# A change to a kernel

A Trainium2 kernel in raw Bass. Each change is traced through the code before it is run; then its result is given, and at the end why.

## The inputs

From the reference program:

~~~python
kernel_name = 'mk_prb_d1_jaxref_r4_a3a1dd'
~~~

The reference program's inputs, by name, type and shape:

~~~text
L0_attn_x: float32 [2, 2048, 256]
L0_attn_Wqk_t: float32 [256, 256]
L0_attn_Wv_t: float32 [256, 256]
L0_attn_Wo_t: float32 [256, 256]
L0_attn_tau_t: float32 [16, 1, 1]
L0_attn_Wqk_c: float32 [256, 256]
L0_attn_Wv_c: float32 [256, 256]
L0_attn_Wo_c: float32 [256, 256]
L0_attn_tau_c: float32 [8, 1, 1]
L0_attn_ln1_w: float32 [256]
L0_attn_ln1_b: float32 [256]
L0_attn_ln2_w: float32 [256]
L0_attn_ln2_b: float32 [256]
L0_attn_gamma1: float32 [256]
L0_attn_gamma2: float32 [256]
L0_ffn_router_W: float32 [256, 8]
L0_ffn_router_b: float32 [8]
L0_ffn_W1: float32 [8, 256, 1024]
L0_ffn_b1: float32 [8, 1024]
L0_ffn_W2: float32 [8, 1024, 256]
L0_ffn_b2: float32 [8, 256]
~~~

## The kernel

This version passes the check below. Parts that the changes do not touch are left out, as marked.

~~~python
from contextlib import ExitStack
import numpy as np
import concourse.bass as bass
from concourse import mybir
F32 = mybir.dt.float32
F32R = mybir.dt.float32r
I32 = mybir.dt.int32
U32 = mybir.dt.uint32
ALU = mybir.AluOpType
ACT = mybir.ActivationFunctionType
AX = mybir.AxisListType
P = 128
EPS = 1e-5
def at_least(eng, sem, value):
    if isinstance(value, int) and value <= 0:
        return
    eng.wait_ge(sem, value)
def apart(eng):
    eng.nop(nofuse=True)
def build(nc, x, Wqk_t, Wv_t, Wo_t, tau_t, Wqk_c, Wv_c, Wo_c, tau_c, ln1_w, ln1_b, ln2_w, ln2_b,
          gamma1, gamma2, router_W, router_b, W1, b1, W2, b2, out):
    NB, S, D = x.shape
    H = tau_t.shape[0]
    CH = tau_c.shape[0]
    DH = D // H
    CD = D // CH
    NE, _, F = W1.shape
    KC = D // P
    FC = F // P
    TOK = NB * S
    TILES = TOK // P
    TB = S // P
    GT = 4
    GROUPS = TILES // GT
    GN = GT * P
    GB = GROUPS // NB
    HC = P // DH
    SLOT_TILES = (TOK - NE) // P + NE
    VW = DH + 1
    NCHUNK = S // 512
    QK_SCALE = 1.0 / float(np.sqrt(DH))
    CQ_SCALE = 1.0 / float(np.sqrt(S))
    xt = x.rearrange("b (t p) d -> p (b t) d", p=P)
    outt = out.rearrange("b (t p) d -> p (b t) d", p=P)
    q_parts = nc.dram_tensor("q_parts", [2, NB * D, S], F32).ap()
    w_parts = nc.dram_tensor("w_parts", [2, NB * H, S], F32).ap()
    x_slots = nc.dram_tensor("x_slots", [SLOT_TILES * P, D], F32).ap()
    y_slots = nc.dram_tensor("y_slots", [SLOT_TILES * P, D], F32).ap()
    xn_rows = nc.dram_tensor("xn_rows", [P, TILES, D], F32).ap()
    a_turned = nc.dram_tensor("a_turned", [NB * D, S], F32).ap()
    b1_cols = nc.dram_tensor("b1_cols", [NE, P, FC], F32).ap()
    with ExitStack() as ctx:
        def sb(name, shape, dt=F32):
            return ctx.enter_context(nc.sbuf_tensor(name, shape, dt))
        def sem(name):
            return ctx.enter_context(nc.semaphore(name))
        ps = ctx.enter_context(nc.psum_tensor("ps", [P, 8, 512], F32))
        XNW = sb("XNW", [P, 3 * 2 * KC * F])
# ... lines 59 to 71 stand in the diff
        wvcT = sb("wvcT", [P, KC, D])
        l1w = sb("l1w", [P, KC])
        l1b = sb("l1b", [P, KC])
        l2w = sb("l2w", [P, D])
        l2b = sb("l2b", [P, D])
        g1r = sb("g1r", [P, D])
        g2r = sb("g2r", [P, D])
        tau_e = sb("tau_e", [P, NB * H])
        tauc = sb("tauc", [P, KC])
        tau_x = sb("tau_x", [1, NB * H * TB // 4])
        ones = sb("ones", [P, P])
        blockones = sb("blockones", [P, P])
        diag = sb("diag", [P, CD])
        gate = sb("gate", [P, TILES])
        pos_u = sb("pos_u", [P, TILES], U32)
        emap = sb("emap", [1, SLOT_TILES], I32)
        nhalf = sb("nhalf", [P, 2, GT])
        mv1 = sb("mv1", [P, 2, GT, 2])
        st1 = sb("st1", [P, 2, GT, 6])
        vv = sb("vv", [P, 2, 2, GT])
        ve1 = vv[:, :, 0]
        rs1 = sb("rs1", [P, 2, GT])
        rs_all = sb("rs_all", [P, 2, TILES])
        nmr = sb("nmr", [P, 2, GT])
        bq = sb("bq", [P, KC])
        bv = sb("bv", [P, D])
        bv_heads = bv[:, :].rearrange("p (h d) -> p h d", h=H)
        xg = sb("xg", [P, 2, GT, D])
        mid = ctx.enter_context(ExitStack())
        stat = mid.enter_context(nc.sbuf_tensor("stat", [P, 2, S], F32R))
        mov = mid.enter_context(nc.sbuf_tensor("mov", [P, 2, S // 2], F32R))
# ... lines 103 to 105 left out
            def take(shape, dt=F32):
                n = int(np.prod(shape))
                words = n if dt == F32 else n // 2
                v = area[:, at[0]:at[0] + words]
                at[0] += words
                assert at[0] <= area.shape[1], at[0]
                if dt != F32:
                    v = v.bitcast(dt)
                if len(shape) > 1:
                    names = "abcdef"[:len(shape)]
                    v = v.rearrange("p (" + " ".join(names) + ") -> p " + " ".join(names),
                                    **{k: s for k, s in zip(names, shape)})
                return v
            return take
        DEEP = 4
        probs = views(shared[:, :])([DEEP, S])
        take = views(shared[:, :])
        xng = take([2, GT, D])
        zg = take([2, GT, D])
        zT = take([2, KC, GN])
        l1bw = take([KC, P])
        rinv = take([TILES])
        qp = views(XN_REST)([2, 2, KC, GN])
        take = views(XN_REST[:, 2 * KC * GN:])
        wqk_raw = take([KC, D])
# ... lines 131 to 137 stand in the diff
        b2s = take([3, D])
        take = views(work[:, :])
        Vh = take([2, TB, VW])
        lent = take([2 * 2 * GN])
        wp = views(lent)([2, 2, GN])
        take_b = views(lent)
        o_rows = take_b([512])
        o_cols = take_b([512])
        hT = take_b([FC, P])
        rec = take([TB])
        big = take([2 * S])
        take_b = views(big)
        qf = take_b([KC, GN])
        sq = take_b([KC, GN])
        qr = take_b([KC, GN])
        wf = take_b([GN])
        wr = take_b([GN])
        spare = take([3 * GN])
        take_b = views(spare)
        lg = take_b([TILES, NE])
        ex = take_b([TILES, NE])
        mask = take_b([TILES, NE])
        cnt = take_b([TILES, NE])
        cum = take_b([TILES, NE])
# ... lines 162 to 168 stand in the diff
        s8i = take([NE]).bitcast(I32)
        io_i = take([SLOT_TILES]).bitcast(I32)
        io_k = take([SLOT_TILES])
        ek = take([SLOT_TILES, NE])
        ek1 = take([SLOT_TILES])
        io_e = take([NE])
        io_ei = take([NE]).bitcast(I32)
        b1row = take([P])
        b1T = take([NE * FC])
        xload = [sem("x_loaded0"), sem("x_loaded1")]
        const_loaded = sem("const_loaded")
        weights_loaded = sem("weights_loaded")
        late_loaded = sem("late_loaded")
        turned_loaded = sem("turned_loaded")
        pool_step = sem("pool_step")
        stats1_step = sem("stats1_step")
        shift_spread = sem("shift_spread")
        shifts_ready = sem("shifts_ready")
        shifts_taken = sem("shifts_taken")
        weights_scaled = sem("weights_scaled")
        neg_mean_ready = sem("neg_mean_ready")
        rinv_step = sem("rinv_step")
        w_rest_ready = sem("w_rest_ready")
        w_upper_ready = sem("w_upper_ready")
        rest_ready = sem("rest_ready")
        q2_ready = sem("q2_ready")
        dve_route_step = sem("dve_route_step")
        consts_made = sem("consts_made")
        zero_made = sem("zero_made")
        slots_zeroed = sem("slots_zeroed")
        var1_ready = sem("var1_ready")
        rstd1_ready = sem("rstd1_ready")
        xn_ready = sem("xn_ready")
        z_ready = sem("z_ready")
# ... lines 203 to 209 stand in the diff
        q_taken = sem("q_taken")
        q_split = sem("q_split")
        v_ready = sem("v_ready")
        v_taken = sem("v_taken")
        w_ready = sem("w_ready")
        w_taken = sem("w_taken")
        w_split = sem("w_split")
        q_stored = [sem("q_stored0"), sem("q_stored1")]
        w_stored = [sem("w_stored0"), sem("w_stored1")]
        b1_turned = sem("b1_turned")
        b1_copied = sem("b1_copied")
        b1_stored = sem("b1_stored")
        lg_ready = sem("lg_ready")
        routed = sem("routed")
        logits_shifted = sem("logits_shifted")
        logits_exp = sem("logits_exp")
        mask_ready = sem("mask_ready")
        ranks_ready = sem("ranks_ready")
        iota_rows = sem("iota_rows")
        rows_set = sem("rows_set")
# ... lines 230 to 240 left out
        def fill_stack(sp, i, hh):
            r0 = i * 2 * DH + hh * DH
            w = w_parts[:, bass.ds(i * 2 + hh, 1), :].rearrange("c h n -> (c h) n")
            for r in range(2):
                at = r * HALF
                for k, part in enumerate((0, 0, 1)):
                    sp.dma_start(stat_raw[at + k * DH:at + (k + 1) * DH, hh], q_parts[part, bass.ds(r0, DH), :]
                                 ).then_inc(stack_loaded[hh], 16)
                for k, part in enumerate((0, 1, 0)):
                    sp.dma_start(mov_raw[at + k * DH:at + (k + 1) * DH, hh].rearrange("d (k n) -> d k n", k=2),
                                 q_parts[part, bass.ds(r0, DH), :].rearrange("d (k r n) -> d r k n", r=2, k=2)[:, r]
# ... lines 252 to 255 left out
        def keep(G, par):
            nc.sync.wait_ge(xn_ready, G + 1)
            nc.sync.dma_start(XN[:, bass.ds(G * GT, GT), :], xng[:, par]).then_inc(xn_kept[par], 16)
            nc.sync.dma_start(xn_rows[:, bass.ds(G * GT, GT), :], xng[:, par]).then_inc(xn_kept[par], 16)
        def store_q(G, par):
            b, tok = G // GB, (G % GB) * GN
            nc.sync.wait_ge(q_split, G + 1)
            for part in range(2):
                nc.sync.dma_start(q_parts[part, bass.ds(b * D, D), bass.ds(tok, GN)]
                     .rearrange("(c p) n -> p c n", p=P), qp[:, par, part]).then_inc(q_stored[par], 16)
        def store_w(G, par):
            b, tok = G // GB, (G % GB) * GN
            nc.sync.wait_ge(w_split, G + 1)
            for c in range(KC):
                nc.sync.dma_start(w_parts[:, bass.ds(b * H + c * HC, HC), bass.ds(tok, GN)].rearrange("c h n -> h c n"),
                     wp[32 * c:32 * c + HC, par]).then_inc(w_stored[par], 16)
        def split_q(G, par):
            nc.vector.wait_ge(q_taken, 2 * G + 2)
            at_least(nc.vector, q_stored[par], 2 * 16 * (G // 2))
            nc.vector.scalar_tensor_tensor(qr, qf, SPLIT, qf, ALU.mult, ALU.subtract).then_inc(rest_ready, 1)
            nc.vector.wait_ge(rest_ready, G + 1)
            nc.vector.scalar_tensor_tensor(qp[:, par, 0], qf, SPLIT, qr, ALU.mult, ALU.subtract
                                   ).then_inc(q2_ready, 1)
            nc.vector.wait_ge(q2_ready, G + 1)
            nc.vector.tensor_tensor(qp[:, par, 1], qf, qp[:, par, 0], ALU.subtract).then_inc(q_split, 1)
        def split_w(G, par):
            rows = slice(0, 64)
            w = wp[rows, par]
            nc.vector.wait_ge(w_taken, G + 1)
            at_least(nc.vector, w_stored[par], 2 * 16 * (G // 2))
            nc.vector.scalar_tensor_tensor(wr[rows], wf[rows], SPLIT, wf[rows], ALU.mult, ALU.subtract
                                   ).then_inc(w_rest_ready, 1)
            nc.vector.wait_ge(w_rest_ready, G + 1)
            nc.vector.scalar_tensor_tensor(w[:, 0], wf[rows], SPLIT, wr[rows], ALU.mult, ALU.subtract
                                   ).then_inc(w_upper_ready, 1)
            nc.vector.wait_ge(w_upper_ready, G + 1)
            nc.vector.tensor_tensor(w[:, 1], wf[rows], w[:, 0], ALU.subtract).then_inc(w_split, 1)
        def fill_v(i, hh):
            head = 2 * i + hh
            nc.gpsimd.tensor_tensor(Vh[:, hh, :, 0:DH], V[:, bass.ds(head // H, 1), :, bass.ds(head % H, 1)]
# ... lines 296 to 301 stand in the diff
        with nc.Block() as block:
            @block.sync
            def _(sp):
                def load_x(G, par):
                    at_least(sp, xn_ready, G - 1)
                    at_least(sp, z_ready, G - 1)
                    sp.dma_start(xg[:, par], xt[:, bass.ds(G * GT, GT), :]).then_inc(xload[par], 16)
                load_x(0, 0)
                load_x(1, 1)
                def weight(dst, src):
                    sp.dma_start(dst, src).then_inc(weights_loaded, 16)
                def const(dst, src):
                    sp.dma_start(dst, src).then_inc(const_loaded, 16)
                weight(wqk_raw, Wqk_t.rearrange("(c p) n -> p c n", p=P))
                for c in range(KC):
                    weight(l1w[:, c:c + 1], ln1_w[c * P:(c + 1) * P].rearrange("(p a) -> p a", a=1))
                weight(wv_raw, Wv_t.rearrange("(c p) n -> p c n", p=P))
                for c in range(KC):
                    const(l1b[:, c:c + 1], ln1_b[c * P:(c + 1) * P].rearrange("(p a) -> p a", a=1))
                const(rw, router_W.rearrange("(c p) e -> p c e", p=P))
                const(rb, router_b.partition_broadcast(P))
                for b in range(NB):
                    const(tau_e[:, b * H:(b + 1) * H], tau_t.rearrange("h a b -> (h a b)").partition_broadcast(P))
# ... lines 325 to 330 left out
                sp.dma_start(b1row[0:NE * FC], b1.rearrange("e (c p) -> (e c) p", p=P)).then_inc(turned_loaded, 16)
# ... lines 332 to 337 left out
                for at in (AUX, HALF + AUX):
                    sp.dma_start(stat_raw[at:at + 2].rearrange("p a (k n) -> p (a k) n", n=P),
                                 ones[0:2, :].unsqueeze(1).broadcast_to([2, 2 * S // P, P])).then_inc(rows_set, 16)
                    sp.dma_start(mov_raw[at + 2:at + 4].rearrange("p a (k n) -> p (a k) n", n=P),
                                 ones[0:2, :].unsqueeze(1).broadcast_to([2, S // P, P])).then_inc(rows_set, 16)
                with sp.Fori(1, GB // 2) as it:
                    for par in range(2):
                        middle(2 * it + par, par)
                middle(GB, 0)
                keep(GB + 1, 1)
                load_x(GB + 3, 1)
                store_w(GB - 1, 1)
                sp.wait_ge(q_stored[0], 2 * 16 * GB // 2)
                sp.wait_ge(q_stored[1], 2 * 16 * GB // 2)
                for par in range(2):
                    sp.wait_ge(w_stored[par], 2 * 16 * GB // 2)
                sp.wait_ge(rows_set, 16 * 4)
                fill_stack(sp, 0, 0)
                store_q(GB, 0)
# ... lines 357 to 361 left out
            def _(pool):
# ... lines 363 to 367 left out
                nc.gpsimd.memset(sel[:, 0:HC], -0.5)
                nc.gpsimd.memset(sel[:, HC:], 0.0)
# ... lines 370 to 377 left out
                nc.gpsimd.affine_select(out=sel[:, 0:HC], in_=sel[:, 0:HC], compare_op=ALU.is_ge, fill=0.0,
# ... lines 379 to 381 left out
                                        compare_op=ALU.is_ge, fill=0.0, base=0, pattern=[[-CD, P // CD], [0, CD]],
                                        channel_multiplier=1).then_inc(pool_step, 1)
                pool.wait_ge(pool_step, 2)
                nc.gpsimd.affine_select(out=sel[:, 0:HC], in_=sel[:, 0:HC], compare_op=ALU.is_ge, fill=0.0,
                                        base=DH - 1, pattern=[[DH, HC]], channel_multiplier=-1)
                nc.gpsimd.affine_select(out=blockones[:, :].rearrange("p (a b) -> p a b", b=CD),
                                        in_=blockones[:, :].rearrange("p (a b) -> p a b", b=CD),
                                        compare_op=ALU.is_ge, fill=0.0, base=CD - 1, pattern=[[CD, P // CD], [0, CD]],
                                        channel_multiplier=-1)
                nc.gpsimd.tensor_copy(io_k[0:1], io_i[0:1]).then_inc(consts_made, 1)
                nc.gpsimd.iota(io_ei, pattern=[[1, NE]], base=0, channel_multiplier=0).then_inc(pool_step, 1)
                pool.wait_ge(pool_step, 3)
                nc.gpsimd.tensor_copy(io_e, io_ei).then_inc(iota_rows, 1)
                def rstd(G, par):
                    pool.wait_ge(var1_ready, G + 1)
                    nc.gpsimd.tensor_tensor(rs_all[:, :, bass.ds(G * GT, GT)], vv[:, par], nhalf[:, :, :], ALU.pow
                                            ).then_inc(rstd1_ready, 1)
                rstd(0, 0)
                rstd(1, 1)
                with pool.Fori(1, GROUPS // 2) as it:
# ... lines 402 to 408 stand in the diff
            def _(dve):
                def stats_x(G, par):
                    def step(n):
                        dve.wait_ge(stats1_step, G * 2 + n)
                        apart(dve)
                    dve.wait_ge(xload[par], 16 * (G // 2) + 16)
                    apart(dve)
                    for t in range(GT):
                        last = nc.vector.bn_stats(st1[:, par, t], xg[:, par, t])
                    last.then_inc(stats1_step, 1)
                    step(1)
                    for t in range(GT):
                        last = nc.vector.bn_aggr(mv1[:, par, t], st1[:, par, t])
                    last.then_inc(stats1_step, 1)
                    step(2)
                    nc.vector.tensor_scalar(vv[:, par, 0], mv1[:, par, :, 1], EPS, None, ALU.add)
                    nc.vector.tensor_scalar(vv[:, par, 1], mv1[:, par, :, 1], 1.0 + EPS, EPS * EPS,
                                            ALU.mult, ALU.add).then_inc(var1_ready, 1)
                def make_z(G, par):
                    dve.wait_ge(rstd1_ready, G + 1)
                    at_least(dve, xn_ready, G - 1)
                    nc.vector.scalar_tensor_tensor(nmr[:, par], mv1[:, par, :, 0], -1.0,
                                                   rs_all[:, 0, bass.ds(G * GT, GT)], ALU.mult, ALU.mult
                                                   ).then_inc(neg_mean_ready, 1)
                    at_least(dve, tr_ready, 2 * (G - 1))
                    for t in range(GT):
                        last = nc.vector.tensor_scalar(zg[:, par, t], xg[:, par, t], mv1[:, par, t, 0:1],
                                                       rs_all[:, 1, bass.ds(G * GT + t, 1)], ALU.subtract, ALU.mult)
# ... lines 437 to 440 left out
                        stats_x(G + 1, 1 - par)
                    if not first:
                        split_q(G - 1, 1 - par)
                    if not isinstance(G, int) or G >= 2:
                        split_w(G - 2, par)
                stats_x(0, 0)
                group(0, 0, first=True)
                dve.wait_ge(const_loaded, 16 * N_CONST)
                nc.vector.tensor_scalar(tau_e[:, :], tau_e[:, :], 2.0 * QK_SCALE, None, ALU.mult).then_inc(scales_made, 1)
                dve.wait_ge(scales_made, 1)
                nc.vector.tensor_copy(tau_x[:, :].rearrange("p (h k) -> p h k", k=TB // 4),
                                      tau_e[0:1, :].unsqueeze(2).broadcast_to([1, NB * H, TB // 4])).then_inc(tau_spread, 1)
                group(1, 1)
                with dve.Fori(1, GROUPS // 2 - 1) as it:
                    for par in range(2):
                        group(2 * it + par, par)
                group(GROUPS - 2, 0)
                group(GROUPS - 1, 1, last=True)
                nc.vector.reciprocal(rinv, rs_all[:, 1]).then_inc(rinv_step, 1)
# ... lines 460 to 467 stand in the diff
                                        ).then_inc(lg_ready, 1)
                split_w(GROUPS - 2, 0)
            @block.scalar
            def _(act):
                def make_xn(G, par):
                    act.wait_ge(neg_mean_ready, G + 1)
                    at_least(act, xn_kept[par], 32 * (G // 2))
                    for t in range(GT):
                        last = nc.scalar.activation(xng[:, par, t], xg[:, par, t], ACT.Identity,
                                                    bias=nmr[:, par, t:t + 1],
                                                    scale=rs_all[:, 0, bass.ds(G * GT + t, 1)])
                    last.then_inc(xn_ready, 1)
# ... lines 480 to 486 stand in the diff
                        act.wait_ge(q_ready, 2 * G + M + 1)
                        if M == 0:
                            at_least(act, q_split, G)
                            at_least(act, w_ready, G)
# ... lines 491 to 505 stand in the diff
                def finish(G, par, last=False):
                    if not last:
# ... lines 508 to 515 stand in the diff
                    nc.scalar.activation(wqk[:, c], wqk_raw[:, c], ACT.Identity, scale=l1w[:, c:c + 1])
                    last = nc.scalar.activation(wv[:, c], wv_raw[:, c], ACT.Identity, scale=l1w[:, c:c + 1])
                last.then_inc(weights_scaled, 1)
                act.wait_ge(consts_made, 1)
                act.wait_ge(const_loaded, 16 * N_CONST)
                for c in range(KC):
                    last = nc.scalar.activation(l1bw[:, c], ones[:, :], ACT.Identity, scale=l1b[:, c:c + 1])
                last.then_inc(shift_spread, 1)
                for k in range(KC):
                    take_turned(0, 0, k)
                act.wait_ge(shifts_ready, 1)
                nc.scalar.copy(bq[:, :], ps[:, 7, 0:KC]).then_inc(shifts_taken, 1)
                make_xn(0, 0)
                act.wait_ge(shifts_taken, 1)
                take_q(0, 0)
                act.wait_ge(shifts_ready, 2)
                nc.scalar.copy(bv[:, :], ps[:, 7, D:2 * D]).then_inc(shifts_taken, 1)
                finish(0, 0)
                group(1, 1)
                with act.Fori(1, GROUPS // 2 - 1) as it:
# ... lines 536 to 540 left out
            def _(pe):
                def turn(G, par, k):
                    if k == 0:
                        pe.wait_ge(z_ready, G + 1)
                    at_least(pe, tr_taken, 2 * (G - 1) + k + 1)
                    for t in range(GT):
                        last = nc.tensor.transpose(ps[:, k, t * P:(t + 1) * P],
                                                   zg[:, par, t, k * P:(k + 1) * P], ident[:, :])
                    last.then_inc(tr_ready, 1)
                def shift_q():
                    pe.wait_ge(weights_loaded, 16 * N_WEIGHTS)
                    pe.wait_ge(const_loaded, 16 * N_CONST)
                    for M in range(KC):
                        for c in range(KC):
                            last = nc.tensor.matmul(ps[:, 7, M:M + 1], wqk_raw[:, c, M * P:(M + 1) * P], l1b[:, c:c + 1],
                                                    start=(c == 0), stop=(c == KC - 1))
                    last.then_inc(shifts_ready, 1)
                def shift_v():
                    pe.wait_ge(shift_spread, 1)
                    pe.wait_ge(shifts_taken, 1)
                    for c in range(KC):
# ... lines 562 to 596 stand in the diff
                    product_q(G, par)
                    if first:
                        shift_v()
# ... lines 600 to 608 stand in the diff
                    turn(0, 0, k)
                shift_q()
                pe.wait_ge(weights_scaled, 1)
                group(0, 0, first=True)
                group(1, 1)
                with pe.Fori(1, GROUPS // 2 - 1) as it:
                    for par in range(2):
                        group(2 * it + par, par)
                group(GROUPS - 2, 0)
                group(GROUPS - 1, 1, last=True)
        take_w = views(XNW[:, :])
        w1s = take_w([3, KC, F])
        w2s = take_w([3, FC, D])
        b1s = take([3, FC])
        take_s = views(spare)
        xsT = take_s([3, KC, P])
        ysb = take_s([3, D])
        HEADS = NB * H
        LAST = HEADS * TB
        START = 48
        TILES_AT = 2 * TB + 2
# ... lines 630 to 711 left out
        def turn_o(head):
            at_least(nc.vector, o_ready, head)
            nc.vector.wait_ge(av_done, TB * (head + 1))
            nc.vector.transpose(o_rows, ps[:, AV]).then_inc(o_turned, 1)
        def norm_o(head):
# ... lines 717 to 720 left out
            nc.vector.tensor_tensor(o[:, :, 0:DH], o[:, :, 0:DH], rec.unsqueeze(2).broadcast_to([P, TB, DH]),
                                    ALU.mult).then_inc(o_scaled, 1)
            nc.vector.wait_ge(o_scaled, head + 1)
            at_least(nc.vector, o_stored, 16 * NCHUNK * head)
            nc.vector.transpose(o_cols, o_rows).then_inc(o_ready, 1)
        with nc.Block() as block:
            @block.sync
            def _(sp):
                def load_stack(head):
                    at_least(sp, logits_ready, 2 * TB * (head - 1))
                    fill_stack(sp, head // 2, head % 2)
                def load_tile(n):
                    tt = n % SLOTS
                    at_least(sp, y_taken, n - SLOTS + 1)
                    e = sp.value_load(emap[0:1, n:n + 1], min_val=0, max_val=NE - 1)
# ... lines 736 to 738 left out
                    get(w1s[:, tt], W1[bass.ds(e, 1)].rearrange("e (c p) f -> p (e c) f", p=P))
                    get(b1s[:, tt], b1_cols[bass.ds(e, 1)].rearrange("e p c -> (e p) c"))
                    get(w2s[:, tt], W2[bass.ds(e, 1)].rearrange("e (c p) n -> p (e c) n", p=P))
                    get(b2s[:, tt], b2[bass.ds(e, 1), :].broadcast_to([P, D]))
# ... lines 743 to 750 left out
                sp.dma_start(b1_cols.rearrange("e p c -> p e c"),
                             b1T.rearrange("p (e c) -> p e c", e=NE)).then_inc(b1_stored, 16)
# ... lines 753 to 767 left out
                for g in range(LAST):
                    if g == TB * (head - 1) and head < HEADS:
                        load_stack(head)
                        head += 1
                    if g == TILES_AT:
                        sp.wait_ge(routed, 1)
                        sp.wait_ge(b1_stored, 16)
                        sp.wait_ge(scattered, 16 * TILES)
# ... lines 776 to 780 left out
                sp.wait_ge(o_stored, 16 * NCHUNK * H)
                sp.wait_ge(v_copied, H)
                sp.dma_start(AT[:, 0], a_turned[0:D].rearrange("(c p) n -> p c n", p=P)).then_inc(at_loaded[0], 16)
# ... lines 784 to 786 left out
            def _(pool):
                def copy_v(head):
                    at_least(pool, av_done, TB * (head - 1))
# ... lines 790 to 795 left out
                for t in range(TILES):
                    if t == TILES // 2:
                        copy_v(2)
                        store_o(0)
                    nc.gpsimd.indirect_dma_start(x_slots, bass.IndirectOffsetOnAxis(ap=pos_u[:, t:t + 1], axis=0),
# ... lines 801 to 804 left out
                for g in range(2 * TB, LAST):
                    if g % TB == 0:
                        head = g // TB - 1
# ... lines 808 to 815 left out
            def _(act):
# ... lines 817 to 821 left out
                def four(q, route=False):
                    act.reg_load(head_scale, tau_bits[0:1, bass.ds(q, 1)])
                    for k in range(DEEP):
                        g = DEEP * q + k
                        if route and k == 2:
                            act.wait_ge(logits_shifted, 1)
                            nc.scalar.activation(ex, lg, ACT.Exp).then_inc(logits_exp, 1)
                        if route and k == 3:
                            act.wait_ge(b1_turned, 1)
                            nc.scalar.copy(wvcT[:, :, :], ps[:, RING + 1].rearrange("p (a b) -> p a b", a=KC))
                            nc.scalar.copy(b1T, ps[:, RING, 0:NE * FC]).then_inc(b1_copied, 1)
                        for half in range(2):
                            act.wait_ge(logits_ready, 2 * g + half + 1)
                            if half == 0:
                                at_least(act, av_done, g - DEEP + 1)
# ... lines 837 to 844 left out
            def _(dve):
                nc.vector.memset(ps[:, AV], 0.0).then_inc(o_cleared, 1)
                def take_unit(u, use):
# ... lines 848 to 859 left out
                    elif kind == "y" and u[2] == FC - 1:
                        dve.wait_ge(y_ready, n + 1)
                        at_least(dve, y_stored[n % SLOTS], 16 * (n // SLOTS))
# ... lines 863 to 869 left out
                def over_experts(v):
                    return v.unsqueeze(2).broadcast_to([P, TILES, NE])
                def over_tiles(v):
                    return v.unsqueeze(1).broadcast_to([P, TILES, NE])
                mx, sm, pm, idx = (s32[:, k] for k in range(4))
                dve.wait_ge(lg_ready, 1)
                mark(nc.vector.tensor_reduce(mx, lg, AX.X, ALU.max))
                nc.vector.tensor_tensor(lg, lg, over_experts(mx), ALU.subtract).then_inc(logits_shifted, 1)
# ... lines 878 to 884 left out
                mark(nc.vector.tensor_tensor(lg, ex, over_experts(gate[:, :]), ALU.is_equal))
                dve.wait_ge(consts_made, 1)
                dve.wait_ge(iota_rows, 1)
                mark(nc.vector.tensor_scalar(s8[:, 0], io_e, float(NE), None, ALU.add))
                mark(nc.vector.scalar_tensor_tensor(lg, lg, -float(NE), over_tiles(s8[:, 0]), ALU.mult, ALU.add))
                mark(nc.vector.tensor_reduce(idx, lg, AX.X, ALU.min))
                nc.vector.tensor_tensor(mask, over_tiles(io_e), over_experts(idx), ALU.is_equal).then_inc(mask_ready, 1)
                dve.wait_ge(ranks_ready, 1)
                mark(nc.vector.tensor_copy(cnt, ps[:, Y, TILES * NE:2 * TILES * NE].rearrange("p (t e) -> p t e", e=NE)))
                for e in range(NE):
                    last = nc.vector.tensor_tensor_scan(cum[:, :, e], ones[:, 0:TILES], cnt[:, :, e], 0.0,
                                                        ALU.mult, ALU.add)
                mark(last)
                mark(nc.vector.tensor_scalar(s8[:, 1], cum[:, TILES - 1], float(P - 1), None, ALU.add))
# ... lines 899 to 901 left out
                mark(nc.vector.tensor_tensor_scan(s8[:, 3], ones[:, 0:NE], s8[:, 2], 0.0, ALU.mult, ALU.add))
# ... lines 903 to 906 left out
                mark(nc.vector.tensor_tensor(cum, ps[:, Y, 0:TILES * NE].rearrange("p (t e) -> p t e", e=NE), cum, ALU.add))
                mark(nc.vector.tensor_tensor(cum, cum, mask, ALU.mult))
                mark(nc.vector.tensor_reduce(mx, cum, AX.X, ALU.add))
                ends = s8[0:1, 3].unsqueeze(1).broadcast_to([1, SLOT_TILES, NE])
                mark(nc.vector.tensor_tensor(ek[0:1], io_k[0:1].unsqueeze(2).broadcast_to([1, SLOT_TILES, NE]), ends,
                                             ALU.is_ge))
                mark(nc.vector.tensor_reduce(ek1[0:1], ek[0:1], AX.X, ALU.add))
                mark(nc.vector.tensor_scalar(ek1[0:1], ek1[0:1], float(NE - 1), None, ALU.min))
# ... lines 915 to 922 left out
                for g in range(LAST):
                    if g % TB == 0 and g > 0:
                        turn_o(g // TB - 1)
                    for u in plan[g]:
                        take_unit(u, use)
                    if g % TB == 0 and g > 0:
                        norm_o(g // TB - 1)
            @block.tensor
            def _(pe):
                def logits(g):
                    hh, m = g // TB % 2, g % TB
                    if m == 0:
                        pe.wait_ge(stack_loaded[hh], 16 * STACK_DMAS * (g // (2 * TB) + 1))
                    for half in range(2):
                        at_least(pe, probs_ready, 2 * g + half - 1)
# ... lines 938 to 943 left out
                def values(g):
                    hh, m = g // TB % 2, g % TB
                    if m == 0:
                        pe.wait_ge(v_copied, g // TB + 1)
                        at_least(pe, o_turned, g // TB)
                    pe.wait_ge(probs_ready, 2 * g + 2)
                    for j in range(NCHUNK):
                        last = nc.tensor.matmul(ps[32 * j:32 * j + VW, AV], Vh[:, hh, m],
                                                probs[:, g % DEEP, j * 512:(j + 1) * 512],
                                                start=(m == 0), stop=(m == TB - 1), tile_position=(0, 32 * j))
                    last.then_inc(av_done, 1)
                def expert(u, use):
                    kind, n = u[0], u[1]
                    slot = n % SLOTS
                    if kind == "y":
                        f = u[2]
                        pe.wait_ge(ring_taken, use[("h", n, f)] + 1)
                        if f == 0:
                            at_least(pe, y_taken, n)
# ... lines 963 to 968 left out
                    if kind == "x":
                        c, k = u[2], use[("x", n)]
                        if c == 0:
                            at_least(pe, ring_taken, k - 1)
# ... lines 973 to 977 left out
                    else:
                        f, c = u[2], u[3]
                        k = use[("h", n, f)]
                        if c == 0:
                            at_least(pe, ring_taken, k - 1)
# ... lines 983 to 990 left out
                def weights_turned():
                    pe.wait_ge(turned_loaded, 16 * 2)
                    nc.tensor.transpose(ps[:, RING, 0:NE * FC], b1row[0:NE * FC], ident[0:NE * FC, 0:NE * FC])
# ... lines 994 to 998 left out
                def ranks():
                    pe.wait_ge(b1_copied, 1)
                    pe.wait_ge(mask_ready, 1)
                    picks, n = mask.rearrange("p t e -> p (t e)"), TILES * NE
# ... lines 1003 to 1019 left out
        late = sb("late", [P, 15616])
        take = views(late[:, :])
        a2T = [take([TOK])]
        a2g = take([2, GT, D])
        pblk = take([NB, KC, P])
        dd = take([NB, KC, CD])
        dm = take([NB, KC, CD])
        ll = take([NB, KC, CD])
        c4 = take([NB, 3, KC])
# ... lines 1029 to 1032 left out
        gram = take_m([NB, KC, D])
        t1 = take_m([NB, KC, D])
        rr = take_m([NB, KC, D])
        mb = take_m([NB, KC, D])
# ... lines 1037 to 1074 left out
        with nc.Block() as block:
            @block.sync
            def _(sp):
                def load(G, par):
                    sp.wait_ge(x_added, G - 1)
                    sp.dma_start(xg[:, par], xt[:, bass.ds(G * GT, GT), :]).then_inc(x_again[par], 16)
                def store(G):
                    sp.wait_ge(fin_taken, 2 * G + 2)
                    sp.dma_start(outt[:, bass.ds(G * GT, GT), :], XN[:, bass.ds(G * GT, GT)]).then_inc(out_stored, 16)
                load_xn(2)
                sp.wait_ge(o_stored, 16 * NCHUNK * NB * H)
                sp.wait_ge(v_copied, NB * H)
                for j in range(NCHUNK):
                    at = slice(j * 512, (j + 1) * 512)
                    sp.dma_start(AT[:, 1, :, at], a_turned[D:2 * D, at].rearrange("(c p) n -> p c n", p=P)
# ... lines 1090 to 1097 left out
            def _(pool):
# ... lines 1099 to 1108 left out
                for G in range(GROUPS):
# ... lines 1110 to 1115 left out
                    for t in range(G * GT, (G + 1) * GT):
                        nc.gpsimd.indirect_dma_start(YG[:, t], None, y_slots,
                                                     bass.IndirectOffsetOnAxis(ap=pos_u[:, t:t + 1], axis=0)
# ... lines 1119 to 1122 left out
            def _(act):
                def take_a2(G, par):
                    for c in range(KC):
                        act.wait_ge(ring3_ready, use_a2(G) + c + 1)
                        nc.scalar.copy(a2T[c][:, G * GN:(G + 1) * GN], ps[:, c]).then_inc(ring3_taken, 1)
                def take_gram(b):
                    act.wait_ge(gram_done, GB * (b + 1))
                    bank = ps[:, 4 + b].rearrange("p (c n) -> p c n", c=KC)
                    nc.scalar.copy(gram[:, b], bank).then_inc(gram_copied, 1)
                    act.wait_ge(corner_turned, b + 1)
                    nc.scalar.copy(gram[:, b, 1, 0:P], bank[:, 1, 0:P]).then_inc(gram_copied, 1)
                def take_t(b):
                    act.wait_ge(t_ready, b + 1)
                    nc.scalar.copy(t1[:, b].rearrange("p c n -> p (c n)"), ps[:, T_BANK[b]]).then_inc(t_copied, 1)
# ... lines 1137 to 1139 left out
                def take_r(b):
                    act.wait_ge(r_ready, b + 1)
                    nc.scalar.copy(rr[:, b].rearrange("p c n -> p (c n)"), ps[:, R_BANK[b]]).then_inc(r_copied, 1)
                def stage_f(G, par):
                    at_least(act, fin_ready, 2 * (G - 1))
                    nc.scalar.copy(a2s[:, par, 0], a2T[0][:, bass.ds(G * GN, GN)])
                    nc.scalar.copy(a2s[:, par, 1], a2T[1][:, bass.ds(G * GN, GN)]).then_inc(staged, 1)
                for G in range(GB):
# ... lines 1148 to 1166 left out
                with act.Fori(GB // 2, GROUPS // 2) as it:
# ... lines 1168 to 1170 left out
            def _(dve):
                turn_o(HEADS - 1)
                dve.wait_ge(o_turned, NB * H)
                nc.vector.memset(ps[:, 4:6], 0.0).then_inc(gram_cleared, 1)
                norm_o(HEADS - 1)
                def tile(v, G, t):
                    return v[:, bass.ds(G * GT + t, 1)].rearrange("p a d -> p (a d)")
                def add_expert(G, par):
                    dve.wait_ge(x_added, G + 1)
                    for t in range(GT):
                        last = nc.vector.scalar_tensor_tensor(tile(XN, G, t), tile(YG, G, t),
                                                              gate[:, bass.ds(G * GT + t, 1)], tile(XN, G, t),
# ... lines 1183 to 1185 left out
                def make_x1(G, par):
# ... lines 1187 to 1189 left out
                    for k in range(2):
                        dve.wait_ge(wo_ready, 2 * G + k + 1)
                        xv = XN[:, bass.ds(G * GT + 2 * k, 2)]
# ... lines 1193 to 1204 left out
                def make_a2(G, par):
                    at_least(dve, gram_done, G - 1)
# ... lines 1207 to 1261 left out
                def final(G, par):
                    add_expert(G, par)
                    for k in range(2):
                        dve.wait_ge(fin_ready, 2 * G + k + 1)
                        xv = XN[:, bass.ds(G * GT + 2 * k, 2)]
# ... lines 1267 to 1270 left out
                for G in range(GB + 1):
# ... lines 1272 to 1283 left out
                dve.wait_ge(gathered, 16 * TILES)
# ... lines 1285 to 1292 left out
                with dve.Fori(GB // 2, GROUPS // 2) as it:
# ... lines 1294 to 1296 left out
            def _(pe):
                def project(G, par):
                    b, at = G // GB, (G % GB) * GN
                    pe.wait_ge(at_loaded[b], 16 if b == 0 else 16 * NCHUNK)
                    for k in range(2):
                        at_least(pe, x1_ready, 2 * (G - 1) + k + 1)
                        for t in range(2):
                            cols = slice(at + (2 * k + t) * P, at + (2 * k + t + 1) * P)
                            for c in range(KC):
                                last = nc.tensor.matmul(ps[:, 2 + k, t * D:(t + 1) * D], AT[:, b, c, cols], wo[:, c],
                                                        start=(c == 0), stop=(c == KC - 1))
                        last.then_inc(wo_ready, 1)
                def turn_a2(G, par):
                    pe.wait_ge(a2_ready, G + 1)
                    for c in range(KC):
                        at_least(pe, ring3_taken, use_a2(G) + c - 1)
# ... lines 1313 to 1316 left out
                def gram_of(G, par):
                    pe.wait_ge(a2_ready, G + 1)
                    bank = ps[:, 4 + G // GB]
# ... lines 1320 to 1328 left out
                def product_t(b):
                    pe.wait_ge(gram_copied, 2 * b + 2)
                    for M in range(KC):
                        for c in range(KC):
                            last = nc.tensor.matmul(ps[:, T_BANK[b], M * D:(M + 1) * D], gram[:, b, c, M * P:(M + 1) * P],
                                                    wqkc[:, c], start=(c == 0), stop=(c == KC - 1))
                    last.then_inc(t_ready, 1)
                def product_dots(b):
                    pe.wait_ge(t_copied, b + 1)
                    at_least(pe, alg_shifted, b)
                    for M in range(KC):
                        for c in range(KC):
                            last = nc.tensor.matmul(ps[:, D_BANK[b], M * P:(M + 1) * P],
                                                    wqkc[:, c, M * P:(M + 1) * P], t1[:, b, c, M * P:(M + 1) * P],
# ... lines 1343 to 1348 left out
                def product_r(b):
                    pe.wait_ge(p_ready, b + 1)
                    at_least(pe, r_copied, b)
# ... lines 1352 to 1362 left out
                def finals(G, par):
                    b = G // GB
                    pe.wait_ge(staged, G + 1)
                    for k in range(2):
                        at_least(pe, fin_taken, 2 * (G - 2) + k + 1)
                        for t in range(2):
                            for c in range(KC):
                                last = nc.tensor.matmul(ps[:, FIN[par] + k, t * D:(t + 1) * D],
                                                        a2s[:, par, c, (2 * k + t) * P:(2 * k + t + 1) * P],
                                                        mb[:, bass.ds(b, 1), c].rearrange("p a n -> p (a n)"),
# ... lines 1373 to 1381 left out
                for G in range(GB):
# ... lines 1383 to 1411 left out
                with pe.Fori(GB // 2, GROUPS // 2) as it:
# ... lines 1413 to 1435 left out
~~~

## The check

Each version is built for the chip and then run in the instruction-level simulator with its race detector on. The run must end, and the outputs must be finite and agree with the reference within bounds. A version can fail by a data race, a semaphore race, a deadlock, NaN or inf, wrong values, a read of memory that it has not written, or a refusal by the build. The simulator fills memory that was never written with NaN and refuses most reads of bytes that still belong to an earlier tile. The race detector takes semaphore waits and drains, with what follows from them, as order. Queue order serves between TensorE's matmuls and transposes, except in the row-tile case below; on another engine it does not order a compute instruction's write after an earlier compute instruction's read, whatever the distance. It also counts as data races, when nothing orders them, two engines on one PSUM bank and 32-partition quadrant, reads included; two matmuls from different row tiles of one tiling mode into one bank and quadrant; and two Pool instructions in which different Q7 cores both read or both write the same 16 partitions, the cores being counted from each operand's start partition. A wait on an engine's compute instruction covers its earlier compute instructions. Most reads of SBUF or PSUM bytes last written under another tensor's name are refused, padding included.

## Change 1, to the kernel above

~~~diff
--- before.py
+++ after.py
@@ -59,13 +59,15 @@
         XN = XNW[:, 0:TILES * D].rearrange("p (t d) -> p t d", t=TILES)
         XN_REST = XNW[:, TILES * D:]
         shared = sb("shared", [P, TILES * D])
-        Vflat = sb("V", [P, NB * TB * D])
-        V = Vflat[:, :].rearrange("p (b m h d) -> p b m h d", b=NB, m=TB, h=H)
-        V_rows = Vflat[:, :].rearrange("p (b t n) -> p b t n", b=NB, t=TB)
-        AT = Vflat[:, :].rearrange("p (b c n) -> p b c n", b=NB, c=KC)
+        VR = D + NE
+        Vflat = sb("V", [P, NB * TB * VR])
+        V_rows = Vflat[:, :].rearrange("p (b m n) -> p b m n", b=NB, m=TB)
+        V = V_rows[:, :, :, 0:D].rearrange("p b m (h d) -> p b m h d", h=H)
+        raw_lg = Vflat[:, :].rearrange("p (t n) -> p t n", n=VR)[:, :, D:VR]
+        AT = Vflat[:, 0:NB * KC * S].rearrange("p (b c n) -> p b c n", b=NB, c=KC)
         YG = shared[:, :].rearrange("p (t d) -> p t d", t=TILES)
         ident = sb("ident", [P, P])
-        early = sb("early", [P, 3 * KC * D])
+        early = sb("early", [P, 3 * KC * D + KC * NE])
         wo = sb("wo", [P, KC, D])
         wqkc = sb("wqkc", [P, KC, D])
         woc = sb("woc", [P, KC, D])
@@ -131,7 +133,8 @@
         wv_raw = take([KC, D])
         take = views(early[:, :])
         wqk = take([KC, D])
-        wv = take([KC, D])
+        wvr = take([KC, VR])
+        wv, rw = wvr[:, :, 0:D], wvr[:, :, D:VR]
         wvc = take([KC, D])
         take = views(early[:, :])
         xs = take([3, D])
@@ -162,7 +165,6 @@
         zero = take([D])
         sel = take([32])
         tri = take([P])
-        rw = take([KC, NE])
         rb = take([NE])
         s32 = take([4, TILES])
         s8 = take([6, NE])
@@ -203,7 +205,6 @@
         xn_kept = [sem("xn_kept0"), sem("xn_kept1")]
         tr_ready = sem("tr_ready")
         tr_taken = sem("tr_taken")
-        router_done = sem("router_done")
         q_ready = sem("q_ready")
         scales_made = sem("scales_made")
         tau_spread = sem("tau_spread")
@@ -296,6 +297,8 @@
                                     .rearrange("p b m h d -> p (b h m) d"),
                                     bv_heads[:, bass.ds(head % H, 1)].broadcast_to([P, TB, DH]), ALU.add
                                     ).then_inc(v_copied, 1)
+        V_BANK = (2, 5, 6, 7)
+        W_BANK = 4
         N_CONST = 4 + NB
         N_WEIGHTS = 4
         N_LATE = 7 + CH
@@ -402,7 +405,7 @@
                     for par in range(2):
                         rstd(2 * it + par, par)
                 pool.wait_ge(scales_made, 1)
-                pool.wait_ge(v_taken, 2 * GB)
+                pool.wait_ge(v_taken, GT * GB)
                 fill_v(0, 0)
                 fill_v(0, 1)
             @block.vector
@@ -460,8 +463,8 @@
                 dve.wait_ge(rinv_step, 1)
                 nc.vector.tensor_tensor(rinv, rinv, rs_all[:, 0], ALU.mult).then_inc(rinv_step, 1)
                 dve.wait_ge(rinv_step, 2)
-                dve.wait_ge(router_done, GROUPS)
-                nc.vector.tensor_tensor(lg, ps[:, 2, 0:TILES * NE].rearrange("p (t e) -> p t e", e=NE),
+                dve.wait_ge(v_taken, GT * GROUPS)
+                nc.vector.tensor_tensor(lg, raw_lg,
                                         rinv.unsqueeze(2).broadcast_to([P, TILES, NE]), ALU.mult).then_inc(rinv_step, 1)
                 dve.wait_ge(rinv_step, 3)
                 nc.vector.tensor_tensor(lg, lg, rb.unsqueeze(1).broadcast_to([P, TILES, NE]), ALU.add
@@ -480,7 +483,7 @@
                 def take_turned(G, par, k):
                     act.wait_ge(tr_ready, 2 * G + k + 1)
                     if k == 0:
-                        at_least(act, v_ready, 2 * (G - 1))
+                        at_least(act, v_ready, GT * (G - 1))
                     nc.scalar.copy(zT[:, par, k], ps[:, k]).then_inc(tr_taken, 1)
                 def take_q(G, par):
                     for M in range(KC):
@@ -491,15 +494,14 @@
                         nc.scalar.activation(sq[:, M], ps[:, 3 + M], ACT.Square, bias=bq[:, M:M + 1])
                         nc.scalar.activation(qf[:, M], ps[:, 3 + M], ACT.Identity, bias=bq[:, M:M + 1]
                                              ).then_inc(q_taken, 1)
-                def take_v(G, k):
-                    b, m0 = G // GB, (G % GB) * GT
-                    act.wait_ge(v_ready, 2 * G + k + 1)
-                    nc.scalar.copy(V_rows[:, bass.ds(b, 1), bass.ds(m0 + 2 * k, 2)].rearrange("p b m n -> p (b m n)"),
-                                   ps[:, 5 + k]).then_inc(v_taken, 1)
+                def take_v(G, t):
+                    act.wait_ge(v_ready, GT * G + t + 1)
+                    nc.scalar.copy(V_rows[:, bass.ds(G // GB, 1), bass.ds((G % GB) * GT + t, 1)]
+                                   .rearrange("p b m n -> p (b m n)"), ps[:, V_BANK[t], 0:VR]).then_inc(v_taken, 1)
                 def take_w(G, par):
                     act.wait_ge(w_ready, G + 1)
                     at_least(act, w_split, G)
-                    nc.scalar.copy(wf[0:64], ps[0:64, 7]).then_inc(w_taken, 1)
+                    nc.scalar.copy(wf[0:64], ps[0:64, W_BANK]).then_inc(w_taken, 1)
                 def group(G, par, last=False):
                     take_q(G, par)
                     finish(G, par, last)
@@ -508,8 +510,8 @@
                         make_xn(G + 1, 1 - par)
                         take_turned(G + 1, 1 - par, 0)
                         take_turned(G + 1, 1 - par, 1)
-                    take_v(G, 0)
-                    take_v(G, 1)
+                    for t in range(GT):
+                        take_v(G, t)
                     take_w(G, par)
                 act.wait_ge(weights_loaded, 16 * N_WEIGHTS)
                 for c in range(KC):
@@ -562,35 +564,28 @@
                         last = nc.tensor.matmul(ps[:, 7, D:2 * D], l1bw[:, c], wv_raw[:, c],
                                                 start=(c == 0), stop=(c == KC - 1))
                     last.then_inc(shifts_ready, 1)
-                def router(G, par):
-                    for t in range(GT):
-                        for c in range(KC):
-                            last = nc.tensor.matmul(ps[:, 2, bass.ds((G * GT + t) * NE, NE)],
-                                                    zT[:, par, c, t * P:(t + 1) * P], rw[:, c],
-                                                    start=(c == 0), stop=(c == KC - 1))
-                    last.then_inc(router_done, 1)
                 def product_q(G, par):
                     pe.wait_ge(tr_taken, 2 * G + 2)
                     for M in range(KC):
                         at_least(pe, q_taken, 2 * (G - 1) + M + 1)
+                        if M == W_BANK - 3:
+                            at_least(pe, w_taken, G)
                         for c in range(KC):
                             last = nc.tensor.matmul(ps[:, 3 + M], wqk[:, c, M * P:(M + 1) * P], zT[:, par, c],
                                                     start=(c == 0), stop=(c == KC - 1))
                         last.then_inc(q_ready, 1)
-                def product_v(G, par, k):
-                    at_least(pe, v_taken, 2 * (G - 1) + k + 1)
-                    for t in range(2):
-                        for c in range(KC):
-                            last = nc.tensor.matmul(ps[:, 5 + k, t * D:(t + 1) * D],
-                                                    zT[:, par, c, (2 * k + t) * P:(2 * k + t + 1) * P], wv[:, c],
-                                                    start=(c == 0), stop=(c == KC - 1))
+                def product_v(G, par, t):
+                    at_least(pe, v_taken, GT * (G - 1) + t + 1)
+                    if V_BANK[t] == 7:
+                        pe.wait_ge(shifts_taken, 2)
+                    for c in range(KC):
+                        last = nc.tensor.matmul(ps[:, V_BANK[t], 0:VR], zT[:, par, c, t * P:(t + 1) * P], wvr[:, c],
+                                                start=(c == 0), stop=(c == KC - 1))
                     last.then_inc(v_ready, 1)
                 def product_w(G):
                     pe.wait_ge(q_taken, 2 * G + 2)
-                    pe.wait_ge(shifts_taken, 2)
-                    at_least(pe, w_taken, G)
                     for c in range(KC):
-                        last = nc.tensor.matmul(ps[32 * c:32 * (c + 1), 7], sel, sq[:, c], start=True, stop=True,
+                        last = nc.tensor.matmul(ps[32 * c:32 * (c + 1), W_BANK], sel, sq[:, c], start=True, stop=True,
                                                 tile_position=(0, 32 * c))
                     last.then_inc(w_ready, 1)
                 def group(G, par, first=False, last=False):
@@ -600,9 +595,8 @@
                     if not last:
                         turn(G + 1, 1 - par, 0)
                         turn(G + 1, 1 - par, 1)
-                    router(G, par)
-                    product_v(G, par, 0)
-                    product_v(G, par, 1)
+                    for t in range(GT):
+                        product_v(G, par, t)
                     product_w(G)
                 pe.wait_ge(consts_made, 1)
                 for k in range(KC):
~~~

### Trace

1. The diff, hunk by hunk.
 - Row width VR = D + NE. `V` grows to NB*TB*VR words; `V_rows`, `V`, `raw_lg` and `AT` become views of it. `early` grows by KC*NE words.
 - `wvr` [KC, VR] holds `wv` and `rw`; `wvc` moves up.
 - `rw` leaves `work`, so `rb` and later pieces move down.
 - `router_done` goes. `V_BANK = (2, 5, 6, 7)` and `W_BANK = 4` come in.
 - Pool's `v_taken` threshold becomes GT*GB.
 - DVE reads `raw_lg` in SBUF, not bank 2, after `v_taken` GT*GROUPS.
 - `take_turned` waits on GT*(G-1); `take_v` is per tile; `take_w` reads bank 4; `finish` loops over four tiles.
 - PE: `router` goes; `product_q` M=1 waits on `w_taken`; `product_v` is per tile; `product_w` writes bank 4 and drops two waits; `group` loops over tiles.

2. Sizes. The layout implies DH=16, KC=2, D=256, S=2048, TB=16, GB=4. With NB=2, GROUPS=8 and TILES=32. XNW holding XN plus a 4096-word `qp` suits F=1024. NE=8 is the largest count whose 2*TILES*NE columns fit a bank, so VR=264. A product of 264 fp32 columns stays in one 512-column bank.

3. Space. Growth is 32*8*4 = 1024 bytes in `V` and 64 in `early`. Estimated persistent words: XNW 12288, shared 8192, V 8448, early 1552, four weights 2048, four rows 1024, xg 2048, the rest about 1100 to 1200, so about 36,750. `stat` and `mov` add 6144. The visible pieces of `work` come to about 9,510 words, giving about 52,400 words or 209,600 bytes. The Trainium skill gives about 208 KiB usable on SBUF, so about 3 KB stays free. `late` at 15616 words is close to what `mid` held. The size of `work` and some allocations stand in left-out lines, so this total is an estimate; nothing printed overflows.

4. Views of `early`. `wqk` 0..512, `wvr` 512..1040, `wvc` 1040..1552: exactly the new size. The second set is `xs` 0..768 and `b2s` 768..1536. Does `wvc` meet a new `b2s` slot? Formerly 1024..1536 met slots 1 and 2; 1040..1552 meets the same two. `rw` is read only by `product_v` in the first block, while `xs` and `b2s` serve the later one.

5. Who writes `wvr`? ACT writes `wv[:, c]` and raises `weights_scaled`; PE waits for it before `group(0, 0, first=True)`. The columns D:VR come from `const(rw, ...)`; `shift_q` makes PE wait for `const_loaded` 16*N_CONST. The count is two `l1b`, `rw`, `rb` and NB taus, 4+NB, unchanged. All 264 columns are ordered before the first read.

6. Shapes. `take_v` writes [1,1,264], flattened to 264 contiguous words, from `ps[:, V_BANK[t], 0:VR]`, also 264. `V` splits columns 0:D into h d; `fill_v` picks one b and one h, leaving m stepping 264 and d stepping 1. `raw_lg` is [P,32,8], like `lg`; t = 16*b + m agrees with the slot `bass.ds((G % GB) * GT + t, 1)`.

7. V banks. First trip, G=0: `at_least(pe, v_taken, GT * (G - 1) + t + 1)` asks for t-3, at most 0, so no wait. G=1, t=0 asks for 1, the first `take_v`. G=4, t=2 asks for 15, which is `take_v(3, 2)`. G=7, t=3 asks for 28, the last copy of group 6. Each bank is read before it is rewritten.

8. Bank 7 also holds both shift products. Can `product_v(0, 0, 3)` overwrite `bv` data? It waits on `shifts_taken` 2, raised by the copy into `bv`. ACT reaches that copy after `take_q(0, 0)` and before `finish(0, 0)`; its wait for `shifts_ready` 2 is met by `shift_v`, which PE issues before its turns. Closed, without a cycle.

9. Bank 4 now carries q's M=1 product and w. Does `product_w(G)` overwrite q data? It waits on `q_taken` 2G+2, raised by the second read of bank 4, which covers the Square before it. Does `product_q(G+1)` M=1 overwrite w? `at_least(pe, w_taken, G)` with G+1 asks for G+1, reached after `take_w(G)`. For G=0 there is no earlier w. That wait also replaces the `w_taken` wait dropped from `product_w`. Its two matmuls use column tiles 0 and 32 of one row tile, in different quadrants.

10. Does the new wait close a cycle? PE at `product_q(3)` M=1 needs `w_taken` 3, so `take_w(2)`, which needs `w_ready` 3 (already issued by PE) and `w_split` 2, from `split_w(1)` in DVE's group 3. The printed waits ahead of it there ask, among others, for `q_taken` 6, already given by `take_q(2)`, for the load of group 4, and for stores of earlier groups. `make_z(3)` asks for `tr_ready` 4, turns 0 and 1. None needs `product_q(3)`. DVE lines 437 to 440 and the body of sync's `middle` are left out, but no printed dependence here leads to `product_q(3)`.

11. The tail. DVE now waits for `v_taken` 32 before `split_w(GROUPS - 2, 0)`. Does `take_v(7, 3)` need that split? ACT first finishes `take_w(6)`, needing `w_split` 6, from `split_w(5)` in DVE's group 7, before the logits. `take_q(7)` needs `q_split` 7 from `split_q(6)`, also in group 7. PE's `product_q(7)` needs `w_taken` 7, given by `take_w(6)`. Only `take_w(7)` needs `split_w(6)`, and it follows all four `take_v(7)`. The count 32 arrives, so no deadlock.

12. `zT` reuse. `take_turned(G)` with k=0 waits for `v_ready` GT*(G-1); G=2 asks for 4, all of `product_v(0)`. The q reads precede on PE, whose matmuls complete in program order by the Trainium skill on TensorE.

13. Pool. `fill_v(0, 0)` and `fill_v(0, 1)` read batch 0, groups 0 to 3: 16 copies, GT*GB = 16. ACT may still write batch 1, from word 16*264, disjoint from those reads.

14. `AT`. `AT[:, 0]` is 4096 words, inside batch 0's 4224; its load waits for `v_copied` H, all batch 0 heads. `AT[:, 1]`, words 4096 to 8192, overlaps the tail of batch 0 and batch 1; its load waits for `v_copied` NB*H. `raw_lg` was read in the first block, and that read leads to `lg_ready` and hence to routing. The tensor name is V throughout.

15. Weighing. Every moved bank, threshold and slice agrees with its producer. The riskiest access is w in bank 4 beside q's second product, closed by `at_least(pe, w_taken, G)` under `if M == W_BANK - 3` and by the `q_taken` wait in `product_w`. The remaining doubt is the small free space and the unseen lines. The forecast is a pass.

Verdict before the run: it passes the check (chance of passing: 88 in 100).

### Result

The version passed the check. It also gave the right result on a Trainium2 chip.

## Why change 1 passed

A near version failed with a data race:

~~~text
PsumBankConflict: PSUM bank conflict (core 0): PE WRITE(ps) and the earlier Activation READ(ps) both use PSUM bank 7, partitions 0-31, and nothing orders them: the earlier instruction is Activation instruction #18 and engine PE is only synchronized with Activation instructions through #9.
Prior Instruction I-617 : ACT TensorCopy wait:S[shifts_ready]>=2 out=[dt.float32@bv_set:[[256, 128], [1, 256]]] in=[dt.float32@ps_set+3840:[[4096, 128], [1, 256]]]  update:S[shifts_taken]++1
[cut]
~~~

From that version to this one:

~~~diff
--- before.py
+++ after.py
@@ -577,4 +577,6 @@
                 def product_v(G, par, t):
                     at_least(pe, v_taken, GT * (G - 1) + t + 1)
+                    if V_BANK[t] == 7:
+                        pe.wait_ge(shifts_taken, 2)
                     for c in range(KC):
                         last = nc.tensor.matmul(ps[:, V_BANK[t], 0:VR], zT[:, par, c, t * P:(t + 1) * P], wvr[:, c],
@@ -583,5 +585,4 @@
                 def product_w(G):
                     pe.wait_ge(q_taken, 2 * G + 2)
-                    pe.wait_ge(shifts_taken, 2)
                     for c in range(KC):
                         last = nc.tensor.matmul(ps[32 * c:32 * (c + 1), W_BANK], sel, sq[:, c], start=True, stop=True,
~~~

The place most easily broken is PSUM bank 7. During group 0 it holds the shift product for `bv`, which ACT reads with `nc.scalar.copy(bv[:, :], ps[:, 7, D:2 * D])`. After the change, `V_BANK = (2, 5, 6, 7)` also makes it the target of `product_v(0, 0, 3)`. The lines that keep it right are `if V_BANK[t] == 7:` and `pe.wait_ge(shifts_taken, 2)`: that copy raises `shifts_taken` to 2.

The near version had this wait only in `product_w`, after all four V products. The message names a PE write against an ACT read of bank 7. The read waits for `shifts_ready` 2 and starts at `ps_set+3840` = 7*512+256, so it is the `bv` copy. PE was synchronized only through ACT #9. Counted from the code, #9 is the `bq` copy and #18 the `bv` copy. The writing matmul is cut from the message; by the code it is in `product_v(0, 0, 3)`, the only bank 7 write that PE issues after `shift_v` and before the `shifts_taken` wait in `product_w(0)`.

Before the change, bank 7's next writer was `product_w`, which held the wait itself. The deciding rule, from the message and the PSUM page, is that two engines must not use one bank and quadrant unordered. The race needs no equal columns. The chip run gave the right result for this version; the near version on a chip is not run.

The trace in hindsight. Step 8 decided it: it found the bank 7 overlap and closed it with `shifts_taken` 2, the wait whose place the near version lacked. Step 11 has one false claim, "Only `take_w(7)` needs `split_w(6)`": `store_w(6)` waits for `w_split` 7 too, so it also needs that split; no cycle follows. The other counts recompute, 15, 28 and 32 for `v_taken` among them. Step 2's DH, NE and F, there inferred, agree with the printed input shapes; the message's 256-column access agrees with D=256. Step 3's total rested on left-out allocations, and step 10 on `make_z`'s unseen callers and `middle`. The pass settles the space and deadlock doubts for these inputs.

To carry over. When a change gives a PSUM bank a new writer, check which reads of that bank by another engine are still pending, and that the wait covering them stands before the new first write, not at the old one.
